# A change to a kernel

A Trainium2 kernel in raw Bass. Each change is traced through the code before it is run; then its result is given, and at the end why.

## The inputs

From the reference program:

~~~python
kernel_name = 'mk_adaln_d1_jaxref_r4_93bb07'
~~~

The reference program's inputs, by name, type and shape:

~~~text
L0_attn_x: float32 [4, 1024, 256]
L0_attn_Wq: float32 [256, 256]
L0_attn_Wk: float32 [256, 256]
L0_attn_Wv: float32 [256, 256]
L0_attn_Wo: float32 [256, 256]
L0_ffn_gate_w: float32 [16, 256]
L0_ffn_w_gate: float32 [16, 256, 128]
L0_ffn_w_up: float32 [16, 256, 128]
L0_ffn_w_down: float32 [16, 128, 256]
L0_ffn_ws_gate: float32 [256, 128]
L0_ffn_ws_up: float32 [256, 128]
L0_ffn_ws_down: float32 [128, 256]
L0_c: float32 [4, 256]
L0_wmod: float32 [256, 1536]
~~~

## The kernel

This version passes the check below. Parts that the changes do not touch are left out, as marked.

~~~python
from contextlib import ExitStack
import concourse.bass as bass
from concourse import mybir
ALU = mybir.AluOpType
ACT = mybir.ActivationFunctionType
AX = mybir.AxisListType
F32 = mybir.dt.float32
BF16 = mybir.dt.bfloat16
I32 = mybir.dt.int32
U32 = mybir.dt.uint32
ds = bass.ds
SP, PE = mybir.EngineType.SP, mybir.EngineType.PE
P = 128
# ... lines 14 to 16 left out
UNROLL = 4
def bass_adaln_attention_moe(nc, x, wq, wk, wv, wo, gate_w, w_gate, w_up, w_down, ws_gate, ws_up,
                             ws_down, cond, w_mod, out):
    B, T, D = x.shape
    NE, _, M = w_gate.shape
# ... lines 22 to 25 left out
    C = D // P
    CH = H // C
    HG = H // 4
    TPB = T // P
    TILES = B * TPB
    GROUP = 4
# ... lines 32 to 35 left out
    MIN_TILES = B * T * TOPK // P
    SURE = MIN_TILES + UNROLL
# ... lines 38 to 42 left out
    DX = D + 2
# ... lines 44 to 49 left out
    EARLY = 3 * UNROLL
# ... lines 51 to 55 left out
    NR = NE + 2 * M
    assert WINDOW == P and D == 2 * P and M == P and H * SINKS == 64
    with ExitStack() as ctx:
        def sb(name, shape, dt=F32):
            return ctx.enter_context(nc.sbuf_tensor(name, shape, dt))
# ... lines 61 to 65 left out
        bank = [ctx.enter_context(nc.psum_tensor(f"bank{i}", [P, 512], F32)) for i in range(8)]
# ... lines 67 to 79 left out
        token2 = sb("token2", [P, TILES])
        h_sb = sb("h_sb", [P, TPB, DX])
        ht = sb("ht", [P, UNROLL, C, P])
        h_flat = h_sb[:].rearrange("p j d -> p (j d)")
        gabs, gsign = [h_flat[0:B, (4 + 2 * n) * D:(6 + 2 * n) * D].rearrange("p (s d) -> p s d", s=2)
                       for n in range(2)]
        ht_flat = ht[:].rearrange("p k c n -> p (k c n)")
# ... lines 87 to 93 left out
        w_route = sb("w_route", [P, C, NR])
        wsd_sb = sb("wsd_sb", [P, D])
# ... lines 96 to 102 stand in the diff
        wmod_sb = sb("wmod_sb", [P, C, 6 * D])
        wmod_flat = wmod_sb[:].rearrange("p c n -> p (c n)")
        kt_bd = wmod_flat[:, 0:H * P].rearrange("p (c i n) -> p c i n", c=C, i=CH)
        mod_col = sb("mod_col", [P, 2 * C * B])
        GA, SB_, CB, GB = range(4)
        NORMED = slice(0, 2), slice(2, TPB - 1), slice(TPB - 1, TPB)
# ... lines 109 to 114 stand in the diff
        mod_bc = sb("mod_bc", [P, B * 4 * D])
        xs = sb("xs", [P, TILES * D])
# ... lines 117 to 151 left out
        o_g = sb("o_g", [P, D])
        st = sb("st", [P, TPB, 6])
# ... lines 154 to 159 stand in the diff
        act_sb = sb("act_sb", [P, UNROLL, M])
        act_t = sb("act_t", [P, UNROLL, P])
# ... lines 162 to 173 left out
        val_all = sb("val_all", [P, TOPK, TILES])
        e_neg = sb("e_neg", [P, TOPK * TILES])
        score = sb("score", [P, TOPK, TILES])
        total = sb("total", [P, TILES])
        w_tok = sb("w_tok", [P, TOPK * TILES])
# ... lines 179 to 192 left out
        full_sel = wmod_flat[:, 6 * P:6 * P + 2 * EARLY * NE].rearrange("p (n t e) -> p n t e", n=2, t=EARLY)
        full_sum = table_mem[5][:, 0:2 * EARLY].rearrange("p (n t) -> p n t", n=2)
# ... lines 195 to 202 left out
        assert SURE % XT == UNROLL
        xt = p_flat[:, 0:XT * DX].rearrange("p (k d) -> p k d", d=DX)
        first_xt = [xt[:, n, :] for n in range(XT)]
# ... lines 206 to 211 stand in the diff
        y_sb = pt_flat[:, 0:UNROLL * D].rearrange("p (k d) -> p k d", d=D)
        row_i = sb("row_i", [P, SURE + UNROLL], I32)
        PAIR = 2
        PAIRS = TILES // PAIR
# ... lines 216 to 221 left out
        tile_mem += tile_mem[0:2 * (PAIRS - AHEAD)]
        tile_mem += [w_gu[:, n * 512:(n + 1) * 512] for n in range(TILES - len(tile_mem))]
# ... lines 224 to 230 stand in the diff
        def weigh_at(t):
            d, odd = divmod(t - half_loaded(0) - LAG - 2, 2)
            return d if d >= 0 and not odd and d < TILES else None
        KEEP = half_loaded(0) + 2 * LAG + UNROLL
        def first_bank(d):
            return bank[4] if d < HEAD else bank[d % 2]
        HEAD = sum(weigh_at(t) is not None for t in range(SURE))
# ... lines 238 to 240 left out
        col_ready mod_out mod_in sm_gate_ps sm_gate_sb
        sm_veps sm_rs sm_xnr sm_chain sm_hr sm_proj sm_vps sm_kqr sm_vr sm_ps sm_sub sm_exp sm_ptr
# ... lines 243 to 249 stand in the diff
        """.split()
        S = {n: sem(n) for n in names}
        ld_x = [sem(f"ld_x{b}") for b in range(B)]
        (xt_in, ex_tr_ps, ex_ht, ex_gu_ps, ex_silu, ex_act_sb, ex_w, ex_y_ps, ex_y_sb, row_ready,
         y_out) = [
            [sem(f"{n}{k}") for k in range(UNROLL)] for n in """
            xt_in ex_tr_ps ex_ht ex_gu_ps ex_silu ex_act_sb ex_w ex_y_ps ex_y_sb row_ready
# ... lines 257 to 260 left out
        def got_sem(p):
# ... lines 262 to 267 left out
            return ld_x[p - AHEAD], 16 + 16
        def got(d, n):
            return got_tile[d][:, n, :]
        def xcols(t):
            return xs[:, ds(t * D, D)]
        def part_no(half, lo=0):
            return half + (half == HALVES - 1 and lo > 0)
        def mbc(b, kind, n=1):
            return mod_bc[:, ds(b * (4 * D) + kind * D, n * D)]
# ... lines 277 to 284 left out
        def wait_apart(eng, s, value):
            eng.wait_ge(s, value)
            if not isinstance(value, int):
                eng.sem_inc(S["waited_apart"], 1)
        def pad_rows(j):
            return pads[:, 2 * j:2 * j + DX]
        def pad_experts(eng, engine, first):
# ... lines 292 to 294 left out
            for j, row in enumerate(rows):
                eng.dma_start(slots[ds(row, P), :], pad_rows(first + j)).then_inc(S["pad_dmas"], 16)
        def tile_count(eng):
            eng.wait_ge(S["tables"], 3)
            last4 = eng.value_load(misc[0:1, NE:NE + 1], min_val=SURE // UNROLL,
                                   max_val=MAX_TILES // UNROLL - 1)
            return last4, eng.snap(last4 + 1)
        def table(engine, first, n, top):
            return nc.values_load_multi_w_load_instructions(
                tab[0:1, ds(first, n)], (engine,), min_val=0, max_val=top,
                skip_runtime_bounds_check_because="the experts' numbers and tiles are clamped where the table is made")[1]
        block = ctx.enter_context(nc.Block())
        @block.sync
        def _(sp):
# ... lines 309 to 319 left out
            for b in range(B):
                dst = xs[:, b * TPB * D:(b + 1) * TPB * D].rearrange("p (j d) -> p j d", d=D)
                sp.dma_start(dst, x[b].rearrange("(j p) d -> p j d", p=P)).then_inc(ld_x[b], 16)
                if b == 0:
                    sp.dma_start(w_route[:, :, NE:NE + M], chunks(ws_gate)).then_inc(S["ld_ws"], 16)
                    sp.dma_start(w_route[:, :, NE + M:NR], chunks(ws_up)).then_inc(S["ld_ws"], 16)
# ... lines 326 to 333 left out
            for b in range(B):
                sp.wait_ge(ld_x[b], 16)
# ... lines 336 to 349 left out
            def load(row, k, t=SURE):
                sp.dma_start(xt_tile(t) if t < SURE else xt[:, UNROLL + k, :], slots[ds(row, P), :]).then_inc(xt_in[k], 16)
# ... lines 352 to 355 left out
            for t in range(EARLY):
                if t % UNROLL == 0:
                    rows = table(SP, TABLE + t, UNROLL, ROWS - P)
                load(rows[t % UNROLL], t % UNROLL, t)
            sp.wait_ge(S["tables"], 1)
            pad_experts(sp, SP, 0)
            pad_experts(sp, SP, NE // 2)
            sp.wait_ge(S["tables"], 2)
# ... lines 364 to 382 left out
            for t in range(EARLY, SURE):
                k, n = t % UNROLL, t // UNROLL
                if k == 0:
                    rows = table(SP, TABLE + t, UNROLL, ROWS - P)
                if t == EARLY:
                    sp.wait_ge(S["pad_dmas"], 16 * (SPARE + NE))
                    for s in scattered:
                        sp.wait_ge(s, 2 * 16 * TOPK * B)
# ... lines 391 to 397 stand in the diff
                    loaded += 1
                if t >= KEEP and (t - KEEP) % 2 == 0:
                    save(kept, 1)
                    kept += 1
                if t == SURE - UNROLL:
                    last4, fours = tile_count(sp)
            with sp.Fori(SURE // UNROLL, fours) as u:
                rows = table(SP, u * UNROLL + TABLE, UNROLL, ROWS - P)
# ... lines 406 to 417 left out
            for k in range(UNROLL):
                wait_apart(sp, y_out[k], fours * 16)
                wait_apart(sp, xt_in[k], fours * 16)
            for p in range(AHEAD, PAIRS):
                load_pair(p)
            for t in range(kept, TILES - GROUP, PAIR):
                save(t, PAIR)
            for t in range(TILES - GROUP, TILES):
                save(t, 1)
            sp.wait_ge(S["saved"], 16 * (kept + (TILES - GROUP - kept) // PAIR + GROUP))
        @block.gpsimd
        def _(pool):
# ... lines 430 to 469 left out
            c.done(pool.iota(token2[:], pattern=[[2 * P, TILES]], base=0, channel_multiplier=2,
# ... lines 471 to 483 left out
            def rsqrt(b, n, r):
                pool.wait_ge(S["ln_veps"], norm_no(b, n))
                pool.tensor_tensor(rstd[:, r], veps[:, r], minus_half[:, r], ALU.pow).then_inc(S["ln_rstd"], 1)
            def scatter(j):
                for k in range(TOPK):
                    pool.indirect_dma_start(
                        out=slots, out_offset=bass.IndirectOffsetOnAxis(ap=slot_i[:, k, j:j + 1], axis=0),
                        in_=h_sb[:, j, :], in_offset=None).then_inc(scattered[j // 2], 16)
            def norms_ahead(b):
                pool.wait_ge(S["ln_veps"], norm_no(b, "a"))
# ... lines 494 to 518 stand in the diff
            for part in range(HALVES - 1, PARTS):
                pool.wait_ge(S["slots_ready"], part + 1)
                for i in range(PART):
                    scatter(GROUP + (part - HALVES + 1) * PART + i)
            def put(col, k):
                pool.indirect_dma_start(out=ys, out_offset=bass.IndirectOffsetOnAxis(ap=row_i[:, col:col + 1], axis=0),
                                        in_=y_sb[:, k, :], in_offset=None).then_inc(y_out[k], 16)
            def add_out(d):
                pool.wait_ge(S["gated_ready"], d + 1)
                pool.tensor_tensor(xcols(d), xcols(d), got(d, 0), ALU.add).then_inc(S["out_ready"], 1)
            for t in range(SURE):
# ... lines 530 to 536 stand in the diff
                    last4, fours = tile_count(pool)
            with pool.Fori(SURE // UNROLL, fours) as u:
                n = pool.snap(u + 1)
                for k in range(UNROLL):
# ... lines 541 to 547 stand in the diff
            copy = lambda o, i: act.activation(o, i, ACT.Copy)
# ... lines 549 to 553 left out
            act.activation(cond_act[:], cond_in[:], ACT.Silu).then_inc(S["cond_ready"], 1)
            act.wait_ge(S["setup_t"], 1)
            copy(cond_t[:].rearrange("p c b -> p (c b)"), bank[0][:, 0:C * B]).then_inc(S["cond_ready"], 1)
            act.wait_ge(S["sm_gate_ps"], 1)
            copy(sm_ga[:], bank[6][0:NB, 0:D]).then_inc(S["sm_gate_sb"], 1)
            act.wait_ge(S["sm_sub"], 1)
            act.activation(sm_p[:], sm_p[:], ACT.Exp, scale=SCALE).then_inc(S["sm_exp"], 1)
            act.wait_ge(S["sm_ps"], 2)
            copy(sm_pt[:].rearrange("p b n -> p (b n)"), bank[5][0:H * SINKS, 0:B * NB]).then_inc(S["sm_ptr"], 1)
            act.wait_ge(S["sm_ps"], 4)
            copy(sm_ot[:].rearrange("p c n -> p (c n)"), bank[7][:, 0:C * NB]).then_inc(S["sm_otr"], 1)
            act.wait_ge(S["const"], N_CONST)
            def tanh(b, j):
                act.wait_ge(S["gu_ps"], b * TPB + j)
                act.activation(sg[:, (j - 1) % UNROLL, :], bank[1][:, NE:NE + M], ACT.Tanh, scale=0.5)\
                    .then_inc(S["tanh_ready"], 1)
            def act_copy(b, j):
                act.wait_ge(S["aps_ready"], b * TPB + j - 1)
                copy(act_t[:, (j - 2) % UNROLL, :], bank[2][:, 0:P]).then_inc(S["act_t_sb"], 1)
            def h_copy(b, j):
                act.wait_ge(S["tr_ps"], b * TPB + j + 1)
                copy(ht[:, j % UNROLL, :, :].rearrange("p c n -> p (c n)"), bank[0][:, 0:D]).then_inc(S["tr_sb"], 1)
            def at_exp(b, g):
                act.wait_ge(S["at_sub"], b * (HG + 1) + g + 1)
                if g == HG:
                    act.activation(p_sink[:], p_sink[:], ACT.Exp, scale=SCALE).then_inc(S["at_exp"], 1)
                    return
                for i in range(4):
                    h = 4 * g + i
                    last = act.activation(p_win[:, h, :], bank[4 + g % 2][:, i * P:(i + 1) * P], ACT.Exp, scale=SCALE,
                                          bias=less_max[:, h:h + 1])
                last.then_inc(S["at_exp"], 1)
            def at_probs(b, g):
                act.wait_ge(S["at_pt"], b * (HG + 1) + g + 1)
                if g < HG:
                    copy(pt_win[:, 4 * g:4 * g + 4, :].rearrange("p h n -> p (h n)"), bank[PT_BANK[g]][:])\
# ... lines 590 to 601 stand in the diff
                act.wait_ge(S["at_q"], b + 1)
                copy(qt[:].rearrange("p c n -> p (c n)"), bank[4][:, 0:D]).then_inc(S["at_qs"], 1)
# ... lines 604 to 607 left out
                second_keys(b, range(3, CH))
# ... lines 609 to 631 stand in the diff
                at_probs(b, 4)
                act_copy(b, 4)
                h_copy(b, 4)
# ... lines 635 to 640 stand in the diff
                act_copy(b, 6)
# ... lines 642 to 646 left out
            act_copy(B, 0)
# ... lines 648 to 662 stand in the diff
                    act.wait_ge(S["both_ready"], d if d < HEAD else d - 1)
                act.activation(first_bank(d)[:, 0:D], got(d, 0), ACT.Copy, scale=w_tok[:, d:d + 1])\
                    .then_inc(S["part_ready"], 1)
            ex_h(0, 1)
            act.wait_ge(S["tables"], 1)
# ... lines 668 to 680 stand in the diff
                if t == SURE - UNROLL:
                    last4, fours = tile_count(act)
# ... lines 683 to 694 stand in the diff
                weigh(d)
        @block.tensor
        def _(pe):
            mm = nc.tensor.matmul
            def transpose(o, i):
                n = i.shape[0]
                return nc.tensor.transpose(o, i, ident[0:n, 0:n])
# ... lines 702 to 713 left out
            for s in range(2 * C):
                for k in range(C):
                    last = mm(bank[2][:, s * B:(s + 1) * B], wmod_sb[:, k, s * P:(s + 1) * P], cond_t[:, k, :],
# ... lines 717 to 722 left out
            for n in (1, 2):
                for k in range(C):
                    last = mm(bank[4 + n][0:B, :], cond_t[:, k, :], wmod_sb[:, k, n * 2 * D:(n + 1) * 2 * D],
# ... lines 726 to 845 left out
            def tr(b, j):
                pe.wait_ge(S["h_ready"], b * TPB + j + 1)
# ... lines 848 to 864 left out
            def down(b, j, first=False, part=None):
# ... lines 866 to 868 left out
                if j == 3:
                    pe.wait_ge(S["wsd_ready"], b + 1)
# ... lines 871 to 876 left out
            def rank(half, lo, hi, added):
                pe.wait_ge(S["masks"], part_no(half, lo) + 1)
# ... lines 879 to 952 left out
            def ex_tr(k, n, t=None):
# ... lines 954 to 960 stand in the diff
            act_tr(B, 0)
# ... lines 962 to 964 left out
            e = table(PE, 0, UNROLL, (NE - 1) * 2 * M)
            ex_tr(0, 1, 0)
            rank(HALVES - 1, PART, GROUP, TILES - 2)
            pe.wait_ge(S["rt_ch"], RT_CH * HALVES + RT_PAIR - AFTER_COUNTED)
            mm(bank[5][:, 0:SEG], ones_b[:], counted_b[:, 1:, :].rearrange("p l e -> p (l e)"), start=True, stop=True)\
                .then_inc(S["cnt_ps"], 1)
            down(B, 1, part=HALVES)
# ... lines 972 to 996 stand in the diff
                if t == 0:
                    down(B, 2)
                if t == TABLE_AT:
# ... lines 1000 to 1026 stand in the diff
            ls = bank[7][:, 0:H * SINKS].rearrange("q (h k) -> q h k", h=H)
            lws = [bank[4 + g % 2][:].rearrange("q (h k) -> q h k", h=4) for g in range(HG)]
            def at_norm(b, at):
                at.done(v.bn_stats(at_stats[:], xcols(b * TPB + TPB - 1)), alone=True)
                at.done(v.bn_aggr(at_mv[:], at_stats[:]))
                v.tensor_scalar(at_rs[:, 0:1], at_mv[:, 1:2], EPS, None, ALU.add).then_inc(S["ln_veps"], 1)
            def at_xn(b):
                dve.wait_ge(S["ln_rstd"], norm_no(b, "a"))
                v.tensor_scalar(at_xn_sb[:], xcols(b * TPB + TPB - 1), at_mv[:, 0:1], at_rs[:, 1:2], ALU.subtract,
                                ALU.mult).then_inc(S["at_xn"], 1)
            def at_modulate(b):
                dve.wait_ge(S["at_xnt"], b + 1)
                for k in range(C):
                    v.tensor_scalar(at_ht[:, k, :], bank[7][:, k * P:(k + 1) * P],
                                    mod_col[:, ds(b + (C + k) * B, 1)], mod_col[:, ds(b + k * B, 1)],
# ... lines 1042 to 1055 left out
            def at_sinks_less_max(b):
                v.tensor_tensor(p_sink[:], ls, m_all[:].unsqueeze(2).to_broadcast([P, H, SINKS]), ALU.subtract)\
# ... lines 1058 to 1064 left out
            def at_add(b, at):
                dve.wait_ge(S["at_out"], b + 1)
                at.done(v.tensor_tensor(o_g[:], bank[5][:, 0:D], mbc(b, GA), ALU.mult))
                tail = xcols(b * TPB + TPB - 1)
                v.tensor_tensor(tail, tail, o_g[:], ALU.add).then_inc(S["at_x"], 1)
            def norm_stats(b, n, ln):
                r = range(TPB)[NORMED[n]]
                for j in r:
                    v.bn_stats(st[:, j, :], xcols(b * TPB + j)).then_inc(S["ln_ch"], 1)
                    ln.n += 1
                dve.wait_ge(S["ln_ch"], ln.n)
                for j in r:
# ... lines 1077 to 1093 stand in the diff
                v.scalar_tensor_tensor(act_sb[:, k % UNROLL, :], sg[:, k % UNROLL, :], 1.0, bank[1][:, NE + M:NR],
                                       ALU.add, ALU.mult).then_inc(S["act_ch"], 1)
                v.tensor_scalar(logit[:, k, :], bank[1][:, 0:NE], SATURATED, None, ALU.min)\
                    .then_inc(S["lg_ready"], 1)
                wait_apart(dve, S["act_ch"], b * TPB + j)
                v.scalar_tensor_tensor(act_sb[:, k % UNROLL, :], bank[1][:, NE:NE + M], 0.5,
                                       act_sb[:, k % UNROLL, :], ALU.mult, ALU.mult).then_inc(S["act_ready"], 1)
                wait_apart(dve, S["lg_ready"], b * TPB + j)
                v.max(top_v[:, k, :], logit[:, k, :]).then_inc(S["top_ch"], 1)
                wait_apart(dve, S["top_ch"], b * (2 * TPB) + 2 * j - 1)
                v.max_index(top_i[:, k, :], top_v[:, k, :], logit[:, k, :]).then_inc(S["top_ch"], 1)
            def add_y(b, j):
                dve.wait_ge(S["y_ps"], b * TPB + j - 2)
                x = xcols(b * TPB + j - 3)
                v.tensor_tensor(x, x, bank[3][:, 0:D], ALU.add).then_inc(S["y_added"], 1)
            rt = Chain(dve, S["rt_ch"])
            def chosen(half, lo=0, hi=GROUP):
                b, g = divmod(half, GPB)
                n, part = hi - lo, part_no(half, lo)
                first = half * GROUP + lo
                r = slice(g * GROUP + lo, g * GROUP + hi)
                dve.wait_ge(S["top_ch"], 2 * (half * GROUP + hi))
# ... lines 1116 to 1122 left out
                for col, src in ((D, token2[:, ds(first, n)]), (D + 1, top_if[:, lo:hi, 0])):
                    v.tensor_copy(h_sb[:, r, col], src).then_inc(S["rt_ch"], 1)
                    rt.n += 1
                v.tensor_copy(val_all[:, :, ds(first, n)], top_v[:, r, 0:TOPK].rearrange("p t k -> p k t"))\
                    .then_inc(S["rt_ch"], 1)
                rt.n += 1
                if hi == GROUP:
                    dve.wait_ge(S["masks"], part + 1)
                    rt.done(v.tensor_reduce(mask_sum[:], mask_b[:].rearrange("p t e -> p e t"), AX.X, ALU.add))
                    rt.done(v.tensor_tensor(counted_b[:, half + 1, :], counted_b[:, half, :], mask_sum[:], ALU.add))
            def ranked(half, lo=0, hi=GROUP):
# ... lines 1134 to 1220 left out
            dve.wait_ge(ld_x[0], 16)
            at, ln = Chain(dve, S["at_ch"]), Chain(dve, S["ln_ch"])
# ... lines 1223 to 1238 left out
            def early_table(step):
# ... lines 1240 to 1249 left out
                else:
# ... lines 1251 to 1256 left out
                    v.tensor_copy(tile_e[:, 0:EARLY], full_sum[:, 0]).then_inc(S["tb"], 1)
# ... lines 1258 to 1266 left out
            def expert_table(step):
                if step == 0:
                    dve.wait_ge(S["cnt_ps"], 1)
                    v.tensor_tensor(misc[:, 0:NE], bank[5][0:1, SEG - NE:SEG], expert_row[0:1, :], ALU.add)\
                        .then_inc(S["tables"], 1)
# ... lines 1272 to 1277 left out
                elif step == 1:
                    tb.done(v.tensor_tensor(seg_n, seg_k[:, NE:], seg_k[:, 0:SEG], ALU.subtract))
                    tb.done(v.tensor_tensor_scan(seg_end, ones_row[:], seg_n, float(EARLY), ALU.mult, ALU.add))
                    v.tensor_scalar(seg_at[:, SEG:], seg_end[:, SEG - 1:], -1.0, None, ALU.mult).then_inc(S["tb"], 1)
                    tb.n += 1
                    tb.done(v.tensor_tensor(seg_at[:, 0:SEG], seg_k[:, NE:], seg_end, ALU.subtract))
                elif step == 2:
# ... lines 1285 to 1287 left out
                    tb.done(v.tensor_tensor(seg_jump, seg_at[:, 1:], seg_at[:, 0:SEG], ALU.subtract))
# ... lines 1289 to 1297 left out
                elif step == 4:
                    dve.wait_ge(S["seg_ps"], 1)
                    tb.done(v.tensor_copy(tile_e[:, EARLY:], bank[4][:, EARLY:TABLE]))
                    v.tensor_scalar(tab[:, EARLY:TABLE], bank[4][0:1, EARLY:TABLE], NE - 1.0, 2.0 * M, ALU.min, ALU.mult)\
                        .then_inc(S["tb"], 1)
                    tb.n += 1
                    tb.done(v.scalar_tensor_tensor(seg_n[0:1, EARLY:TABLE], tile_e[0:1, EARLY:], float(CAP),
                                                   bank[4][0:1, P + EARLY:P + TABLE], ALU.mult, ALU.add))
                    v.tensor_scalar(tab[:, TABLE + EARLY:2 * TABLE], seg_n[0:1, EARLY:TABLE], float(P), None, ALU.mult)\
                        .then_inc(S["tables"], 1)
                elif step == 5:
# ... lines 1309 to 1311 left out
                    v.tensor_scalar(misc[:, NE:NE + 1], n_fours[:, 1:2], -ROUND, float(SURE // UNROLL), ALU.add, ALU.max)\
                        .then_inc(S["tables"], 1)
# ... lines 1314 to 1321 stand in the diff
                h_tile(b, 0, first)
                if not first:
# ... lines 1324 to 1326 left out
                if not first:
                    chosen(b * GPB - 1)
                h_tile(b, 1, first)
                if not first:
                    add_y(b, 0)
                if first:
                    dve.wait_ge(S["x_small"], 16 * B)
                    norm_stats(b, 1, ln)
# ... lines 1335 to 1337 left out
                if not first:
                    dve.wait_ge(S["y_ps"], b * TPB - 1)
                    ranked(b * GPB - 1)
                h_tile(b, 2, first)
                if not first:
# ... lines 1343 to 1347 left out
                h_tile(b, 3, first)
                if not first:
# ... lines 1350 to 1353 left out
                h_tile(b, 4, first)
# ... lines 1355 to 1358 left out
                h_tile(b, 5, first)
                ranked(b * GPB)
                placed(b * GPB)
                if b + 1 < B:
                    dve.wait_ge(ld_x[b + 1], 16)
                    at_norm(b + 1, at)
                    norm_stats(b + 1, 0, ln)
# ... lines 1366 to 1369 left out
                h_tile(b, 6, first)
# ... lines 1371 to 1376 left out
                norm_stats(b, 2, ln)
                add_y(b, 5)
                activation(b, 6)
                h_tile(b, 7, first)
                add_y(b, 6)
                if b == B - 1:
                    dve.wait_ge(S["ld_exp"], 16 * (2 * C + 1))
                    dve.wait_ge(S["early_ready"], 1)
# ... lines 1385 to 1390 stand in the diff
                if b + 1 < B:
                    norm_stats(b + 1, 1, ln)
# ... lines 1393 to 1401 left out
            def token_weights():
# ... lines 1403 to 1409 left out
                for n in range(TOPK):
                    tb.done(v.scalar_tensor_tensor(w_tok[:, n * TILES:(n + 1) * TILES], score[:, n, :], ROUTE_SCALE,
# ... lines 1412 to 1418 stand in the diff
                    dve.wait_ge(xt_in[k], xt_loads(t))
                else:
                    wait_apart(dve, xt_in[k], n * 16)
                x = xt_tile(t) if isinstance(t, int) else xt[:, UNROLL + k, :]
                v.scalar_tensor_tensor(row_i[:, col:col + 1], x[:, D + 1:DX], tile_e[:, ds(t, 1)], x[:, D:D + 1],
                                       ALU.not_equal, ALU.add).then_inc(row_ready[k], 1)
            def both(d):
                dve.wait_ge(S["part_ready"], d + 1)
                v.scalar_tensor_tensor(bank[5][:, d % 2 * D:(d % 2 + 1) * D], got(d, 1), w_tok[:, d + TILES:d + TILES + 1],
                                       first_bank(d)[:, 0:D], ALU.mult, ALU.add).then_inc(S["both_ready"], 1)
            def gated(d):
                dve.wait_ge(S["both_ready"], d + 1)
                v.tensor_tensor(got(d, 0), bank[5][:, d % 2 * D:(d % 2 + 1) * D], mbc(d // TPB, GB), ALU.mult)\
# ... lines 1432 to 1434 left out
            expert_table(1)
            add_y(B, 2)
# ... lines 1437 to 1448 stand in the diff
                    gated(weigh_at(t - 1))
                if t < 2:
# ... lines 1451 to 1453 left out
                if t == EARLY + 2:
                    token_weights()
# ... lines 1456 to 1466 stand in the diff
                both(d)
                gated(d)
# ... lines 1469 to 1493 left out
~~~

## The check

Each version is built for the chip and then run in the instruction-level simulator with its race detector on. The run must end, and the outputs must be finite and agree with the reference within bounds. A version can fail by a data race, a semaphore race, a deadlock, NaN or inf, wrong values, a read of memory that it has not written, or a refusal by the build. The simulator fills memory that was never written with NaN and refuses most reads of bytes that still belong to an earlier tile. The race detector takes semaphore waits and drains, with what follows from them, as order. Queue order serves between TensorE's matmuls and transposes, except in the row-tile case below; on another engine it does not order a compute instruction's write after an earlier compute instruction's read, whatever the distance. It also counts as data races, when nothing orders them, two engines on one PSUM bank and 32-partition quadrant, reads included; two matmuls from different row tiles of one tiling mode into one bank and quadrant; and two Pool instructions in which different Q7 cores both read or both write the same 16 partitions, the cores being counted from each operand's start partition. A wait on an engine's compute instruction covers its earlier compute instructions. Most reads of SBUF or PSUM bytes last written under another tensor's name are refused, padding included.

## Change 1, to the kernel above

~~~diff
--- before.py
+++ after.py
@@ -96,7 +96,7 @@
         wsd_gated = sb("wsd_gated", [P, D])
         w_gu = sb("w_gu", [P, NE * C * 2 * M])
         w_dn = sb("w_dn", [P, NE * D])
-        w_now = sb("w_now", [P, 2, C, 2 * M])
+        w_now = sb("w_now", [P, UNROLL, C, 2 * M])
         cond_in = sb("cond_in", [B, D])
         cond_act = sb("cond_act", [B, D])
         cond_t = sb("cond_t", [P, C, B])
@@ -109,6 +109,8 @@
         norms = ["a0", "00", "10"]
         for b in range(B):
             norms += [f"a{b + 1}", f"0{b + 1}", f"2{b}", f"1{b + 1}"] if b + 1 < B else [f"2{b}"]
+        def scale_no(b, j):
+            return b * (TPB - 1) + j
         def norm_no(b, n):
             return norms.index(f"{n}{b}") + 1
         PT_BANK = 6, 6, 4, 6, 5
@@ -154,6 +156,8 @@
         mv = sb("mv", [P, TPB, 2])
         veps = sb("veps", [P, TPB])
         rstd = sb("rstd", [P, TPB])
+        less_mean = sb("less_mean", [P, TPB])
+        scaled = sb("scaled", [P, TPB - 1, D])
         centred = sb("centred", [P, 2, D])
         sm_hrep = centred[:].rearrange("p a d -> p (a d)")
         sg = sb("sg", [P, UNROLL, M])
@@ -206,6 +210,8 @@
         first_xt += [wmod_flat[:, 12 * P + n * DX:12 * P + (n + 1) * DX] for n in range(EARLY - len(first_xt))]
         def xt_tile(t):
             return first_xt[t] if t < EARLY else xt[:, t % XT, :]
+        def half_bank(first, k):
+            return bank[first + k % 2][:, k // 2 * D:(k // 2 + 1) * D]
         def xt_loads(t):
             return max(t // UNROLL + 1, EARLY // UNROLL) * 16
         pt_flat = pt_win[:].rearrange("p h n -> p (h n)")
@@ -224,7 +230,7 @@
         got_tile = [m.rearrange("p (n d) -> p n d", n=TOPK) for m in tile_mem]
         got_pair = {p: (pair_mem[p - 8] if p < AHEAD else w_gu[:, (p - AHEAD) * 1024:(p - AHEAD + 1) * 1024])
                     .rearrange("p (t n d) -> p t n d", t=PAIR, n=TOPK) for p in range(8, PAIRS)}
-        LAG = 2 * UNROLL
+        LAG = 2 * UNROLL + 2
         def half_loaded(h):
             started = lambda h: (h + 1) * PER_HALF + NE
             return started(h) if h >= FULL_BY else min(started(h) + EARLY, started(FULL_BY))
@@ -243,7 +249,7 @@
         sm_or sm_otr sm_done
         at_ch at_xn at_xnt at_h at_q at_k at_v at_qs at_ks at_vs at_log at_sub
         at_exp at_pt at_pts at_o at_on at_ot at_ots at_out at_x
-        ln_ch ln_veps ln_rstd h_cent h_ready wsd_ready
+        ln_ch ln_veps ln_rstd x_centred x_scaled h_cent h_ready wsd_ready
         tr_ps tr_sb gu_ps tanh_ready act_ch act_ready aps_ready act_t_sb y_ps y_added lg_ready top_ch rt_ch masks rank_ps
         rank_read slots_ready
         early_ready cnt_ps seg_ready seg_ps tb tables waited_apart e_ready part_ready both_ready gated_ready out_ready saved
@@ -391,7 +397,7 @@
                 sp.wait_ge(ex_tr_ps[k], n if t >= EARLY + UNROLL else n - 1)
                 sp.wait_ge(row_ready[k], n - 1)
                 load(rows[k], k, t)
-                if weigh_at(t + 1) is not None or t >= SURE - 8:
+                if weigh_at(t + 1) is not None or t >= SURE - 10:
                     if loaded % GROUP == 0:
                         half_done(loaded // GROUP)
                     load_rows(loaded)
@@ -494,25 +500,39 @@
                 pool.tensor_tensor(at_rs[:, 1:2], at_rs[:, 0:1], minus_half[:, 0:1], ALU.pow)\
                     .then_inc(S["ln_rstd"], 1)
                 rsqrt(b, 0, NORMED[0])
+            def scale(b, j):
+                pool.wait_ge(S["x_centred"], scale_no(b, j) + 1)
+                pool.tensor_tensor(scaled[:, j, :], scaled[:, j, :], mbc(b, CB), ALU.mult).then_inc(S["x_scaled"], 1)
             norms_ahead(0)
             pool.wait_ge(S["ld_ws"], 48)
             pool.wait_ge(S["mod_in"], 16 * B)
+            scale(0, 0)
+            scale(0, 1)
             for b in range(B):
                 rsqrt(b, 1, NORMED[1])
+                scale(b, 2)
+                scale(b, 3)
                 if b > 0:
                     pool.wait_ge(S["slots_ready"], b * GPB)
                     scatter(GROUP)
+                scale(b, 4)
+                if b > 0:
                     scatter(GROUP + 1)
                     pool.wait_ge(S["y_ps"], b * TPB)
                 pool.tensor_tensor(wsd_gated[:], wsd_sb[:], mbc(b, GB), ALU.mult).then_inc(S["wsd_ready"], 1)
                 if b > 0:
                     scatter(GROUP + 2)
+                scale(b, 5)
+                if b > 0:
                     scatter(GROUP + 3)
+                scale(b, 6)
                 pool.wait_ge(S["slots_ready"], b * GPB + 1)
                 scatter(0)
                 scatter(1)
                 if b + 1 < B:
                     norms_ahead(b + 1)
+                    scale(b + 1, 0)
+                    scale(b + 1, 1)
                 rsqrt(b, 2, NORMED[2])
                 scatter(2)
                 scatter(3)
@@ -530,7 +550,7 @@
                 pool.wait_ge(row_ready[t % UNROLL], t // UNROLL + 1)
                 pool.wait_ge(ex_y_sb[t % UNROLL], t // UNROLL + 1)
                 put(t, t % UNROLL)
-                d = weigh_at(t - 2)
+                d = weigh_at(t - 1)
                 if d is not None:
                     add_out(d)
                 if t == SURE - UNROLL:
@@ -541,7 +561,7 @@
                     wait_apart(pool, row_ready[k], n)
                     wait_apart(pool, ex_y_sb[k], n)
                     put(SURE + k, k)
-            for d in range(sum(weigh_at(t - 2) is not None for t in range(SURE)), TILES):
+            for d in range(sum(weigh_at(t - 1) is not None for t in range(SURE)), TILES):
                 add_out(d)
         @block.scalar
         def _(act):
@@ -590,12 +610,21 @@
                         .then_inc(S["at_pts"], 1)
                 else:
                     copy(pt_sink[:], bank[PT_BANK[g]][0:H * SINKS, 0:P]).then_inc(S["at_pts"], 1)
+            def centre(b, j):
+                act.wait_ge(S["ln_veps"], norm_no(b, 0 if j < 2 else 1))
+                if b > 0:
+                    act.wait_ge(S["h_ready"], (b - 1) * TPB + j + 1)
+                act.activation(scaled[:, j, :], xcols(b * TPB + j), ACT.Identity, bias=less_mean[:, j:j + 1])\
+                    .then_inc(S["x_centred"], 1)
             def second_keys(b, heads):
                 for i in heads:
                     last = act.activation(kt_bd[:, 1, i, :], bank[4][:, 2 * P:3 * P], ACT.Copy,
                                           scale=own_rows[:, i:i + 1])
                 if i == CH - 1:
                     last.then_inc(S["at_qs"], 1)
+            act.wait_ge(ld_x[0], 16)
+            centre(0, 0)
+            centre(0, 1)
             for b in range(B):
                 if b > 0:
                     tanh(b, 0)
@@ -609,23 +638,32 @@
                 act.wait_ge(S["at_v"], b + 1)
                 copy(v_aug[:, :, 0:DH], bank[6][:, 0:D].rearrange("p (h s) -> p h s", s=DH))\
                     .then_inc(S["at_vs"], 1)
+                if b > 0:
+                    centre(b, 2)
+                    centre(b, 3)
                 tanh(b, 1)
                 if b > 0:
                     act_copy(b, 1)
                 h_copy(b, 1)
                 at_exp(b, 0)
+                if b == 0:
+                    centre(b, 2)
+                    centre(b, 3)
+                centre(b, 4)
                 tanh(b, 2)
                 at_probs(b, 0)
                 act_copy(b, 2)
                 h_copy(b, 2)
                 at_exp(b, 1)
                 at_exp(b, 2)
+                centre(b, 5)
                 tanh(b, 3)
                 at_probs(b, 1)
                 act_copy(b, 3)
                 h_copy(b, 3)
                 at_exp(b, 3)
                 at_exp(b, 4)
+                centre(b, 6)
                 at_probs(b, 2)
                 tanh(b, 4)
                 at_probs(b, 3)
@@ -635,6 +673,9 @@
                 tanh(b, 5)
                 act.wait_ge(S["at_ot"], b + 1)
                 copy(o_t[:].rearrange("p c n -> p (c n)"), bank[6][:, 0:D]).then_inc(S["at_ots"], 1)
+                if b + 1 < B:
+                    centre(b + 1, 0)
+                    centre(b + 1, 1)
                 act_copy(b, 5)
                 h_copy(b, 5)
                 tanh(b, 6)
@@ -648,15 +689,15 @@
             act_copy(B, 1)
             def ex_h(k, n):
                 act.wait_ge(ex_tr_ps[k], n)
-                copy(ht[:, k, :, :].rearrange("p c n -> p (c n)"), bank[k % 2][:, 0:D]).then_inc(ex_ht[k], 1)
+                copy(ht[:, k, :, :].rearrange("p c n -> p (c n)"), half_bank(0, k)).then_inc(ex_ht[k], 1)
             def ex_y(k, n, stored):
                 act.wait_ge(ex_y_ps[k], n)
                 if stored is not None:
                     act.wait_ge(y_out[k], stored * 16)
-                copy(y_sb[:, k, :], bank[6 + k % 2][:, 0:D]).then_inc(ex_y_sb[k], 1)
+                copy(y_sb[:, k, :], half_bank(6, k)).then_inc(ex_y_sb[k], 1)
             def ex_s(k, n):
                 act.wait_ge(ex_gu_ps[k], n)
-                act.activation(sg[:, k, :], bank[2 + k % 2][:, 0:P], ACT.Silu).then_inc(ex_silu[k], 1)
+                act.activation(sg[:, k, :], half_bank(2, k)[:, 0:P], ACT.Silu).then_inc(ex_silu[k], 1)
             def weigh(d):
                 act.wait_ge(*got_sem(d // PAIR))
                 if d > 0:
@@ -668,13 +709,14 @@
             act.activation(e_neg[:], val_all[:].rearrange("p k t -> p (k t)"), ACT.Exp, scale=-1.0)\
                 .then_inc(S["e_ready"], 1)
             act.activation(silu_first[:], ones_row[0:1, 0:1], ACT.Silu)
+            ex_h(1, 1)
             for t in range(SURE):
                 k, n = t % UNROLL, t // UNROLL + 1
-                if t < SURE - 1:
-                    ex_h((k + 1) % UNROLL, n if k < UNROLL - 1 else n + 1)
+                if t < SURE - 2:
+                    ex_h((t + 2) % UNROLL, (t + 2) // UNROLL + 1)
                 ex_s(k, n)
-                if t >= 1:
-                    ex_y((t - 1) % UNROLL, (t - 1) // UNROLL + 1, (t - 1) // UNROLL if t > UNROLL else None)
+                if t >= 2:
+                    ex_y((t - 2) % UNROLL, (t - 2) // UNROLL + 1, (t - 2) // UNROLL if t >= UNROLL + 2 else None)
                 d = weigh_at(t)
                 if d is not None:
                     weigh(d)
@@ -683,12 +725,18 @@
             with act.Fori(SURE // UNROLL, fours) as u:
                 n = act.snap(u + 1)
                 ex_h(0, n)
-                for k in range(UNROLL):
+                ex_y(2, u, u - 1)
+                ex_h(1, n)
+                ex_s(0, n)
+                ex_y(3, u, u - 1)
+                for k in range(1, UNROLL):
                     if k < UNROLL - 1:
                         ex_h(k + 1, n)
                     ex_s(k, n)
-                    ex_y((k - 1) % UNROLL, n if k >= 1 else u, u if k >= 1 else u - 1)
-            ex_y(UNROLL - 1, fours, last4)
+                    if k < UNROLL - 1:
+                        ex_y(k - 1, n, u)
+            for k in (UNROLL - 2, UNROLL - 1):
+                ex_y(k, fours, last4)
             for k in (UNROLL - 2, UNROLL - 1):
                 wait_apart(act, ex_ht[k], fours)
             for d in range(HEAD, TILES):
@@ -954,7 +1002,7 @@
                 pe.wait_ge(xt_in[k], n * 16 if t is None else xt_loads(t))
                 x = xt[:, UNROLL + k, :] if t is None else xt_tile(t)
                 for c in range(C):
-                    last = transpose(bank[k % 2][:, c * P:(c + 1) * P], x[:, c * P:(c + 1) * P])
+                    last = transpose(half_bank(0, k)[:, c * P:(c + 1) * P], x[:, c * P:(c + 1) * P])
                 last.then_inc(ex_tr_ps[k], 1)
             gate_up(B, 0)
             rank(HALVES - 1, 0, PART, TILES - 3)
@@ -972,25 +1020,26 @@
             pe.wait_ge(S["lg_ready"], TILES)
             pe.wait_ge(S["act_t_sb"], TILES)
             pe.wait_ge(S["ld_exp"], 16 * (2 * C + 1))
+            ex_tr(1, 1, 1)
             def ex_gu(k, n):
                 pe.wait_ge(ex_ht[k], n)
                 pe.wait_ge(ex_w[k], n)
                 for half in range(2):
                     for c in range(C):
-                        last = mm(bank[2 + k % 2][:, half * P:(half + 1) * P],
-                                  w_now[:, k % 2, c, half * M:(half + 1) * M],
+                        last = mm(half_bank(2, k)[:, half * P:(half + 1) * P],
+                                  w_now[:, k, c, half * M:(half + 1) * M],
                                   ht[:, k, c, :], start=(c == 0), stop=(c == C - 1))
                 last.then_inc(ex_gu_ps[k], 1)
-            def ex_dn(k, e, n, twice=True):
+            def ex_dn(k, e, n, again=True):
                 pe.wait_ge(ex_act_sb[k], n)
-                if twice:
-                    pe.wait_ge(ex_y_sb[(k - 2) % UNROLL], n if k >= 2 else n - 1)
-                mm(bank[6 + k % 2][:, 0:D], act_t[:, k, :], w_dn[:, ds(e, D)], start=True, stop=True)\
+                if again:
+                    pe.wait_ge(ex_y_sb[k], n - 1)
+                mm(half_bank(6, k), act_t[:, k, :], w_dn[:, ds(e, D)], start=True, stop=True)\
                     .then_inc(ex_y_ps[k], 1)
             for t in range(SURE):
                 k, n = t % UNROLL, t // UNROLL + 1
-                if t < SURE - 1:
-                    ex_tr((k + 1) % UNROLL, None, t + 1)
+                if t < SURE - 2:
+                    ex_tr((t + 2) % UNROLL, None, t + 2)
                 if t == 1:
                     pe.wait_ge(S["y_added"], TILES)
                 ex_gu(k, n)
@@ -1000,27 +1049,31 @@
                     pe.wait_ge(S["seg_ready"], 1)
                     mm(bank[4][:, 0:2 * P], ones_b[:], seg_diag[:].rearrange("p n t -> p (n t)"), start=True, stop=True)\
                         .then_inc(S["seg_ps"], 1)
-                if t >= 1:
-                    ex_dn((k - 1) % UNROLL, e[(k - 1) % UNROLL], n if k >= 1 else n - 1, t >= 3)
+                if t >= 2:
+                    ex_dn((t - 2) % UNROLL, e[(t - 2) % UNROLL], (t - 2) // UNROLL + 1, t - 2 >= UNROLL)
                 if t == EARLY:
                     pe.wait_ge(S["tables"], 2)
-                if k == 0 and t > 0:
-                    e = table(PE, t, UNROLL, (NE - 1) * 2 * M)
+                if k == 1 and t > 1:
+                    e = table(PE, t - 1, UNROLL, (NE - 1) * 2 * M)
                 if t == SURE - UNROLL:
                     last4, fours = tile_count(pe)
             with pe.Fori(SURE // UNROLL, fours) as u:
-                e = table(PE, u * UNROLL - 1, UNROLL + 1, (NE - 1) * 2 * M)
+                e = table(PE, u * UNROLL - 2, UNROLL, (NE - 1) * 2 * M)
                 n = pe.snap(u + 1)
                 ex_tr(0, n)
-                ex_dn(UNROLL - 1, e[0], u)
-                for k in range(UNROLL):
+                ex_dn(2, e[0], u)
+                ex_tr(1, n)
+                ex_gu(0, n)
+                ex_dn(3, e[1], u)
+                for k in range(1, UNROLL):
                     if k < UNROLL - 1:
                         ex_tr(k + 1, n)
                     ex_gu(k, n)
-                    if k >= 1:
-                        ex_dn(k - 1, e[k], n)
-            e = table(PE, last4 * UNROLL + UNROLL - 1, 1, (NE - 1) * 2 * M)
-            ex_dn(UNROLL - 1, e[0], fours)
+                    if k < UNROLL - 1:
+                        ex_dn(k - 1, e[k + 1], n)
+            e = table(PE, last4 * UNROLL + UNROLL - 2, 2, (NE - 1) * 2 * M)
+            ex_dn(2, e[0], fours)
+            ex_dn(3, e[1], fours)
         @block.vector
         def _(dve):
             v = nc.vector
@@ -1077,17 +1130,25 @@
                     v.bn_aggr(mv[:, j, :], st[:, j, :]).then_inc(S["ln_ch"], 1)
                     ln.n += 1
                 dve.wait_ge(S["ln_ch"], ln.n)
+                if n < 2:
+                    v.tensor_scalar(less_mean[:, NORMED[n]], mv[:, NORMED[n], 0], -1.0, None, ALU.mult)\
+                        .then_inc(S["ln_ch"], 1)
+                    ln.n += 1
                 v.tensor_scalar(veps[:, NORMED[n]], mv[:, NORMED[n], 1], EPS, None, ALU.add)\
                     .then_inc(S["ln_veps"], 1)
             def h_tile(b, j, first):
                 dve.wait_ge(S["ln_rstd"], norm_no(b, 0 if j < 2 else 1 if j < TPB - 1 else 2))
-                v.scalar_tensor_tensor(centred[:, j % 2, :], xcols(b * TPB + j), mv[:, j, 0:1], mbc(b, CB),
-                                       ALU.subtract, ALU.mult).then_inc(S["h_cent"], 1)
+                if j == TPB - 1:
+                    v.scalar_tensor_tensor(centred[:, 0, :], xcols(b * TPB + j), mv[:, j, 0:1], mbc(b, CB),
+                                           ALU.subtract, ALU.mult).then_inc(S["h_cent"], 1)
                 if not first:
                     dve.wait_ge(scattered[j // 2], b * (2 * 16 * TOPK))
-                wait_apart(dve, S["h_cent"], b * TPB + j + 1)
-                v.scalar_tensor_tensor(h_sb[:, j, 0:D], centred[:, j % 2, :], rstd[:, j:j + 1], mbc(b, SB_),
-                                       ALU.mult, ALU.add).then_inc(S["h_ready"], 1)
+                if j == TPB - 1:
+                    wait_apart(dve, S["h_cent"], b + 1)
+                else:
+                    dve.wait_ge(S["x_scaled"], scale_no(b, j) + 1)
+                v.scalar_tensor_tensor(h_sb[:, j, 0:D], scaled[:, j, :] if j < TPB - 1 else centred[:, 0, :],
+                                       rstd[:, j:j + 1], mbc(b, SB_), ALU.mult, ALU.add).then_inc(S["h_ready"], 1)
             def activation(b, j):
                 k = (j - 1) % TPB
                 dve.wait_ge(S["tanh_ready"], b * TPB + j)
@@ -1314,8 +1375,8 @@
             DVEE = mybir.EngineType.DVE
             def ex_weights(k, e, n):
                 if n is not None:
-                    dve.wait_ge(ex_gu_ps[(k - 2) % UNROLL], n)
-                v.tensor_copy(w_now[:, k % 2, :, :], w_gu[:].rearrange("p (c n) -> p c n", c=C)[:, :, ds(e, 2 * M)])\
+                    dve.wait_ge(ex_gu_ps[k], n)
+                v.tensor_copy(w_now[:, k, :, :], w_gu[:].rearrange("p (c n) -> p c n", c=C)[:, :, ds(e, 2 * M)])\
                     .then_inc(ex_w[k], 1)
             for b in range(B):
                 first = b == 0
@@ -1385,6 +1446,7 @@
                     e = table(DVEE, 0, UNROLL, (NE - 1) * 2 * M)
                     ex_weights(0, e[0], None)
                     ex_weights(1, e[1], None)
+                    ex_weights(2, e[2], None)
                 if b + 1 < B:
                     at_modulate(b + 1)
                 activation(b, 7)
@@ -1412,7 +1474,7 @@
                                                   total[:], ALU.mult, ALU.mult))
             def ex_act(k, n):
                 dve.wait_ge(ex_silu[k], n)
-                v.tensor_tensor(act_t[:, k, :], bank[2 + k % 2][:, P:2 * P], sg[:, k, :], ALU.mult)\
+                v.tensor_tensor(act_t[:, k, :], half_bank(2, k)[:, P:2 * P], sg[:, k, :], ALU.mult)\
                     .then_inc(ex_act_sb[k], 1)
             def rows(t, col, k, n):
                 if isinstance(t, int):
@@ -1437,12 +1499,12 @@
             for t in range(SURE):
                 k, n = t % UNROLL, t // UNROLL + 1
                 rows(t, t, k, n)
+                if t == EARLY - 3:
+                    dve.wait_ge(S["tables"], 2)
+                if k == 1:
+                    e = table(DVEE, t + 3, UNROLL, (NE - 1) * 2 * M)
+                ex_weights((t + 3) % UNROLL, e[(t + 3) % UNROLL], (t + 3) // UNROLL if t > 0 else None)
                 ex_act(k, n)
-                if t == EARLY - 2:
-                    dve.wait_ge(S["tables"], 2)
-                if k == 2:
-                    e = table(DVEE, t + 2, UNROLL, (NE - 1) * 2 * M)
-                ex_weights((k + 2) % UNROLL, e[(k + 2) % UNROLL], n)
                 if weigh_at(t) is not None:
                     both(weigh_at(t))
                 if weigh_at(t - 1) is not None:
@@ -1456,11 +1518,11 @@
                 if t == SURE - UNROLL:
                     last4, fours = tile_count(dve)
             with dve.Fori(SURE // UNROLL, fours) as u:
-                e = table(DVEE, u * UNROLL + 2, UNROLL, (NE - 1) * 2 * M)
+                e = table(DVEE, u * UNROLL + 3, UNROLL, (NE - 1) * 2 * M)
                 n = dve.snap(u + 1)
                 for k in range(UNROLL):
+                    ex_weights((k + 3) % UNROLL, e[k], n if k > 0 else u)
                     ex_act(k, n)
-                    ex_weights((k + 2) % UNROLL, e[k], n)
                     wait_apart(dve, y_out[k], u * 16)
                     rows(u * UNROLL + k, SURE + k, k, n)
             for d in range(HEAD, TILES):
~~~

### Trace

1. The diff, in order.
 - `w_now` grows from 2 to UNROLL slots.
 - `scale_no`, `less_mean`, `scaled` and `x_centred`/`x_scaled` are new.
 - `half_bank(first, k)` gives `bank[first + k % 2]`, columns `k // 2 * D` onward.
 - `LAG` becomes 10. The SP load condition becomes `SURE - 10`, and Pool uses `weigh_at(t - 1)`.
 - Pool gains `scale`, and ACT gains `centre`, feeding `h_tile`.
 - ACT `ex_h`/`ex_s`/`ex_y` and PE `ex_tr`/`ex_gu`/`ex_dn` move to half banks 0/1, 2/3 and 6/7. In the unrolled loop `ex_tr` and `ex_h` run two tiles ahead, and `ex_dn` and `ex_y` two behind.
 - DVE weights run three tiles ahead, placed before `ex_act`.

2. The layer-norm path. DVE writes `less_mean` before the `veps` instruction that increments `ln_veps`. `centre(0, 0)` waits `norm_no(0, 0)` = 2, so the write is covered, because a wait on an engine's compute instruction covers its earlier compute instructions. ACT writes `scaled[:, j, :]`, Pool waits `x_centred` at `scale_no + 1`, and DVE waits `x_scaled`. Numbers run b*7+j, and both ACT and Pool issue j in order 0..6 per batch, so the counts match. For b = 1, `centre` waits `h_ready` at j + 1, so DVE's read of the old `scaled` is finished. `less_mean` is rewritten by `norm_stats(b + 1, 0)` after `h_tile(b, 5)`, whose `x_scaled` wait reaches back to `centre(b, 1)`. `mbc(b, CB)` on Pool follows the `mod_in` wait. All operands are in SBUF, which is legal for Pool. This closes.

3. Could the new ACT and Pool waits form a cycle? `centre(b + 1, 0)` stands before `h_copy(b, 5)` on ACT and needs DVE's `norm_stats(b + 1, 0)`, which follows `ranked(b * GPB)`. PE's order of `rank` against tile 5 is left out, so nothing printed shows a cycle. It stays undecided and does not carry the verdict.

4. `h_tile` for j = 7 uses `centred[:, 0, :]` with `h_cent` at b + 1, one increment per batch. The count agrees.

5. `w_now` slots. `ex_weights(t + 3)` fills slot (t + 3) % 4, last read by `ex_gu(t - 1)`. It waits `ex_gu_ps[k]` at (t + 3) // 4; at t = 1 that is slot 0, value 1, which is tile 0. At t = 0 slot 3 has no earlier user. In the Fori, k = 0 waits slot 3 at u and the others wait n. This closes.

6. Space: `w_now` adds 4 KiB, `scaled` 7 KiB and `less_mean` 32 B per partition. The total cannot be formed from the printed lines.

7. PSUM sharing, with D = 256. k = 0 and k = 2 both use bank 0 for transposes, columns 0:256 and 256:512, and both cover all four quadrants. The Trainium skill's PSUM page states that two engines on one bank and quadrant collide even on disjoint columns. Is each PE write into a bank ordered after the reads of the other half?

8. First trip, bank 0. PE runs `ex_tr(0, 1, 0)`, later `ex_tr(1, 1, 1)`, then at t = 0 `ex_tr(2, None, 2)`, and only after that `ex_gu(0, 1)` with `pe.wait_ge(ex_ht[k], n)`. ACT's `ex_h(0, 1)` reads `half_bank(0, 0)`, which is bank 0. `ex_tr(2)` waits only `xt_in[2]` at `xt_loads(2)` = 48, a count of SP loads.
 PE's preceding waits are `lg_ready`, `act_t_sb` at TILES and `ld_exp`. The last `act_t_sb` increment belongs to `act_copy(B, 1)`, which ACT issues before `ex_h(0, 1)`; it therefore says nothing about `ex_h(0, 1)`. The `cnt_ps` and `tables` exchange runs from PE and DVE to ACT after `ex_h(0, 1)`, with no return to PE. PE's `rt_ch` wait is on a DVE chain. In the printed lines only `ex_gu` makes PE wait on `ex_ht`. No order from `ex_h(0, 1)` to `ex_tr(2)` is visible. Before the change, t = 0 wrote bank 1, and `ex_gu(0)` had waited `ex_ht[0]` before bank 0 was rewritten at t = 1.

9. Middle trip, t = 9. `ex_tr` of tile 11 writes bank 1, and `ex_h` of tile 9 reads bank 1. Before this PE has done `ex_gu(8)`, which waits for `ex_h(8)`, and `ex_dn(6)`, which waits `ex_act_sb` for tile 6. That one follows `ex_s(6)`, and ACT issued `ex_h(8)` just before `ex_s(6)`. `ex_h(9)` is issued at ACT's t = 7, before `ex_s(7)`, and PE learns of `ex_act(7)` only in `ex_dn(7)` at the end of t = 9. The load of tile 11 is one of the EARLY = 12 loads and waits on nothing here. So `ex_h(9)` is unordered with `ex_tr(11)`.

10. Banks 2 and 3. `ex_gu(t)` shares its bank with tile t - 2, read by ACT `ex_s(t - 2)` and DVE `ex_act(t - 2)`. PE before `ex_gu(t)` holds `ex_ht` for t (issued by ACT before `ex_s(t - 2)`), `ex_w` for t (issued by DVE at t - 3, before `ex_act(t - 3)`), and `ex_act_sb` for t - 3 from the previous trip. None covers `ex_act(t - 2)`. For t = 2: `ex_gu(2)` writes bank 2 columns 256:512 while `ex_act(0)` may read columns 128:256. PE waits on tile 0's `ex_act_sb` only afterwards, in `ex_dn(0)`. This is a second unordered pair.

11. Banks 6 and 7. `ex_dn(t - 2)` waits its own half, `ex_y_sb[k]` at n - 1, which is tile t - 6. The other half is tile t - 4, read by `ex_y(t - 4)` after `ex_s(t - 2)` on ACT. The wait on `ex_act_sb` reaches `ex_s(t - 2)` only. The removed line `pe.wait_ge(ex_y_sb[(k - 2) % UNROLL], ...)` was the one that covered this bank. A third unordered pair.

12. Last trips and the Fori keep the same shape: `ex_tr(2, n)` precedes `ex_gu(1, n)` and follows only `ex_gu(0, n)` and `ex_dn(3)`. `ex_gu(0, n)` does wait for `ex_h(0, n)`, so bank 0 happens to be ordered there. `ex_tr(1, n)` comes before any wait on the current trip's `ex_ht`, while bank 1's other half held tile 3, whose `ex_h` `ex_gu(3)` had awaited, so it is ordered too. `ex_gu(2, n)` against `ex_act(0, n)` stays open, since `ex_dn(0)` follows it.

13. Weighing: the normalisation path and the weight slots close on counted semaphores. The PSUM halves do not: PE writes one half while ACT or DVE may still read the other half of the same bank and quadrants, in banks 0 to 3 and 6 to 7, from the first expert tiles on. No semaphore orders them on any schedule, so the race detector should report a PSUM bank conflict, first around `ex_tr(2)` against `ex_h(0)`. The unprinted PE order of step 3 is a lesser risk.

Verdict before the run: it fails with a data race (chance of passing: 9 in 100).

### Result

The version failed with a data race.

~~~text
PsumBankConflict: PSUM bank conflict (core 0): PE WRITE(bank0) and the earlier Activation READ(bank0) both use PSUM bank 0, partitions 0-31, and nothing orders them: the earlier instruction is Activation instruction #268 and engine PE is only synchronized with Activation instructions through #267.
Prior Instruction I-2337 : ACT Activation wait:S[ex_tr_ps0]>=1 out=[dt.float32@ht_set:[[1024, 128], [1, 256]]] in=[dt.float32@bank0_set:[[512, 128], [1, 256]], 0, 1, 0] func=ActivationFunctionType.Copy  update:S[ex_ht0]++1
Current Instruction I-3891 :  PE Matmult wait:S[xt_in2]>=48 out=[dt.float32@bank0_set+256:[[512, 128], [1, 128]]] in=[dt.float32@ident_set:[[128, 128], [1, 128]], dt.float32@p_mem_set+516:[[2064, 128], [1, 128]]] start_tensor_calc=True stop_tensor_calc=True is_transpose=True tile_size=(128, 128) tile_position=(0, 0) 
~~~

## Trying a fix

Step 8 found this: I-3891, the write of ex_tr(2) at bank0_set+256, waits only xt_in2 >= 48, while I-2337, Activation #268, is ex_h(0, 1) reading bank 0. Steps 10 and 11 name the same slip in banks 2, 3, 6 and 7, mended too.

~~~diff
--- before.py
+++ after.py
@@ -1034,5 +1034,5 @@
                 pe.wait_ge(ex_act_sb[k], n)
                 if again:
-                    pe.wait_ge(ex_y_sb[k], n - 1)
+                    pe.wait_ge(ex_y_sb[(k - 2) % UNROLL], n if k >= 2 else n - 1)
                 mm(half_bank(6, k), act_t[:, k, :], w_dn[:, ds(e, D)], start=True, stop=True)\
                     .then_inc(ex_y_ps[k], 1)
@@ -1040,7 +1040,10 @@
                 k, n = t % UNROLL, t // UNROLL + 1
                 if t < SURE - 2:
+                    pe.wait_ge(ex_ht[k], n)
                     ex_tr((t + 2) % UNROLL, None, t + 2)
                 if t == 1:
                     pe.wait_ge(S["y_added"], TILES)
+                if t >= 2:
+                    pe.wait_ge(ex_act_sb[(t - 2) % UNROLL], (t - 2) // UNROLL + 1)
                 ex_gu(k, n)
                 if t == 0:
@@ -1051,5 +1054,5 @@
                         .then_inc(S["seg_ps"], 1)
                 if t >= 2:
-                    ex_dn((t - 2) % UNROLL, e[(t - 2) % UNROLL], (t - 2) // UNROLL + 1, t - 2 >= UNROLL)
+                    ex_dn((t - 2) % UNROLL, e[(t - 2) % UNROLL], (t - 2) // UNROLL + 1, t >= 4)
                 if t == EARLY:
                     pe.wait_ge(S["tables"], 2)
~~~

Each PE write now follows the reads of tile t - 2 in its bank. In the Fori, ex_gu(k) already follows ex_ht and the ex_act_sb wait of the ex_dn two tiles back, so only the ex_y_sb wait changes there. Every awaited event needs only earlier PE work, so no cycle appears, and no memory is added. The remaining risk is a fault hidden behind this one, in left-out load and save lines or in the wait on tables at EARLY - 3. Chance of passing: 77 in 100.

The patched version passed the check.

The run bears out the diagnosis; the patched version was not run on a chip. It cures the fault at the price of overlap between a write to one half and the read of the other. The forecast's "reads of tile t - 2" holds with t as the tile written; by the t of the loop, `ex_tr` awaits tile t, `ex_gu` tile t - 2 and `ex_dn` tile t - 4. Putting `ex_gu` before the two-ahead `ex_tr` would also order banks 0 and 1. No run tested the hunks alone.

## Why change 1 failed

The rule is the check's: two engines on one PSUM bank and quadrant need an order, reads included. The PSUM page of the Trainium skill measured a matmul write against a ScalarE read at disjoint columns raising `PSUM_COLLISION`; on a chip the read could return wrong data. Before the change `ex_gu` came between the copy and the write, and `ex_weights` two tiles ahead followed `ex_act`, so the `ex_w` wait covered banks 2 and 3.

The trace in hindsight. The forecast was right, and step 8 decided it.

Step 12 is false in part. "`ex_gu(2, n)` against `ex_act(0, n)` stays open, since `ex_dn(0)` follows it": in the failing Fori, k = 1 issues `ex_dn(0, e[2], n)`, whose `ex_act_sb[0]` wait comes before `ex_gu(2, n)` at k = 2. So "the Fori keep the same shape" is false too. Its `ex_y` copies of the other half come before the `ex_s` that `ex_dn` awaits, except for the first trip's `ex_dn(2, e[0], u)` and `ex_dn(3, e[1], u)`, whose tiles come from the unrolled loop. The second is still ordered, by the `ex_ht` wait of `ex_gu(0, n)`; the first stays open.

Steps 9 to 11 hold on recount for the unrolled loop; no message reports them. The patched version orders them by the added `ex_ht` and `ex_act_sb` waits and `ex_y_sb[(k - 2) % UNROLL]`. Step 3 rested on left-out lines and step 6 on an unformed total; the passing run settles both for the simulator.

To carry over. When a pipeline runs further ahead and two tiles are packed into halves of one PSUM bank, check that each TensorE write is ordered after the other half's earlier reads as well as its own, by its own wait or by one that came before. Disjoint columns of one bank and quadrant do not separate engines.
